# A change to a kernel

A Trainium2 kernel in raw Bass. Each change is traced through the code before it is run; then its result is given, and at the end why.

## The inputs

From the reference program:

~~~python
kernel_name = 'mk_conv_preact_d4_conv_nchw8_r2_9cd7cc'
~~~

The reference program's inputs, by name, type and shape:

~~~text
x: float32 [16, 8, 256, 256]
L1_conv_ln_gamma: float32 [128]
L1_conv_ln_beta: float32 [128]
L1_conv_in_proj_w: float32 [512, 128]
L1_conv_conv_w: float32 [256, 1, 4]
L1_conv_conv_b: float32 [256]
L1_conv_x_proj_w: float32 [72, 256]
L1_conv_dt_proj_w: float32 [256, 8]
L1_conv_dt_proj_b: float32 [256]
L1_conv_A_log: float32 [256, 32]
L1_conv_D: float32 [256]
L1_conv_out_proj_w: float32 [128, 256]
L2_conv_weight: float32 [8, 8, 3, 3]
L2_conv_bias: float32 [8]
L3_conv_weight: float32 [8, 8, 3, 3]
L3_conv_bias: float32 [8]
~~~

## The kernel

This version passes the check below. Parts that the changes do not touch are left out, as marked.

~~~python
from contextlib import ExitStack
import concourse.bass as bass
from concourse import mybir
F32 = mybir.dt.float32
BF16 = mybir.dt.bfloat16
ALU = mybir.AluOpType
ACT = mybir.ActivationFunctionType
P = 128
B, C, H, W = 16, 8, 256, 256
R = 4
TH, TW = H // R, W // R
L = TH * TW
BAND = H // (P // C)
NB = H // BAND
BANDS = BAND // R
T = 512
NC = L // T
TROWS = T // TW
CB = T // W
DI = 256
NH = DI // P
S = 32
DTR = 8
TAPS = 4
PAD = TAPS - 1
XR = 2 * S + DTR
ER = 2 * 3 * C
BORDER = -2.0
EPS = 1e-5
H_RING, HC_RING = 3, 3
AHEAD = 4
C_GROUP, C_RING = 1, 4
A_RING = 3
U_RING = 4
B_RING = 2
POOL_U = [0, 2, 6, 9, 11, 14, 17, 19, 24, 27]
DVE_U = [s for s in range(S) if s not in POOL_U]
ND, NP = len(DVE_U), len(POOL_U)
U_AHEAD = sum(s < U_RING for s in POOL_U)
LAG = 4
GS = 4
LOG_EXP = "natural_log_exp_and_others"
CENTER, VAR, OUT = 0, 3, (5, 5, 8)
X_AT, Z_AT = ((6, 6, 7, 7), (9, 9, 10, 10)), ((12,), (14,))
XPROJ, DT_AT = (17, 17), ((21,), (23,))
CENTERED, RSTD, SCALE, LAYER_NORM = 0, 2, 1, 4
COPY_X, COPY_Z, SILU, RESIDUAL = (7, 10), (11, 13), 14, 7
GATE, STORE_X2, BASE = 2, RESIDUAL + 1, 12
SPLIT_HI, SPLIT_REST, SPLIT_MID, SPLIT_LO, STORE_C, MOVE_PARTS = 16, 17, 18, 19, 18, 20
SPLUS_IN, SOFTPLUS, SUM_DT, DT_X, NEXT_G1 = (21, 23), 23, (23, 24), (25, 27), 30
PLACES = ((15, 16, 18, 19, 22), (24, 25, 26, 27, 28), (29, 30, 31, S + 1, S + 2))
CONV_AT = {}
for n, places in enumerate((((1, 0), (1, 1), (1, 2), (2, 0), (2, 1), (2, 2), (3, 0), (3, 1)),
                            ((4, 0), (4, 1), (4, 2), (5, 0), (5, 1), (5, 2), (6, 0), (7, 0)))):
    for k, (c, place) in enumerate(places):
        CONV_AT[n, k] = [c * S + s for s in PLACES[place]]
MEAN_AT = {"joint": (0, 23), "z1": (3, 30), "x1": (6, 24)}
VAR_AT = {"joint": (0, 26), "z1": (4, 1), "x1": (6, 27)}
DIL_SLOTS, ADD_DILATED, STORE_ROWS = (6, 9, 11, 13, 15), 18, 21
PAD_PARTS = 4
PAD_NORM = ("joint", "z1")
PADDED_AT = ((0, 28), (4, 3))
EDGES_AT = ((1, 0), (4, 8))
LOAD_Z = (0, STORE_X2 + 1)
RAW_STATS, Z_STATS = (0, 9), (0, 14)
X1_STATS = [(5, 24 + k) for k in range(NC - 1)] + [(6, 18)]
X1_LOADS = ([(5, BASE + 2 + n) for n in range(4)], [(6, BASE + 1)])
RAW_PIECES = 4
RAW_DMAS = RAW_PIECES + 2
RAW, Z0, Z1, X1 = range(4)
NORMS = {"raw_first": (RAW, RAW + 1), "x1_first": (X1, X1 + 1), "joint": (RAW, Z0 + 1), "z1": (Z1, Z1 + 1),
         "x1": (X1, X1 + 1), "z0_last": (Z0, Z0 + 1), "z1_last": (Z1, Z1 + 1)}
def tensor_extras(c, s):
    at_state = {("center", c): [CENTER], ("var", c): [VAR], ("out", c): OUT, ("xproj", c): XPROJ}
    for half in range(NH):
        at_state["x", c, half] = X_AT[half]
        at_state["z", c, half] = Z_AT[half]
        at_state["dt", c, half] = DT_AT[half]
    work = [(part, use) for use, states in at_state.items() for part, at in enumerate(states) if at == s]
    for (n, k), states in CONV_AT.items():
        work += [(part, ("conv", n, k)) for part, at in enumerate(states) if at == c * S + s]
    for name in MEAN_AT:
        if MEAN_AT[name] == (c, s):
            work.append((0, ("gn_mean", name)))
        if VAR_AT[name] == (c, s):
            work.append((0, ("gn_var", name)))
    return work
def n_parts(use):
    return {"x": TAPS, "conv": 5, "conv_last": 5, "out": NH + 1, "out_last": NH + 1, "xproj": NH}.get(use[0], 1)
def bank_of(use):
    return 0 if use[0] in ("center", "var", "x", "z", "xproj", "dt") else 1
FIRST_USES = [("gn_mean", "raw_first"), ("gn_var", "raw_first"), ("gn_mean", "x1_first"), ("gn_var", "x1_first"),
              ("center", -1), ("var", -1), ("x", -1, 0), ("x", -1, 1), ("z", -1, 0), ("z", -1, 1), ("xproj", -1),
              ("dt", -1, 0), ("dt", -1, 1)]
BODY_USES = [use for c in range(NC) for s in range(S) for part, use in tensor_extras(c, s)
             if part == n_parts(use) - 1]
LAST_USES = ([("out_last", 0), ("gn_mean", "z0_last"), ("gn_var", "z0_last")] + [("conv_last", 0, k) for k in range(NC)]
             + [("gn_mean", "z1_last"), ("gn_var", "z1_last")] + [("conv_last", 1, k) for k in range(NC)])
BY_BANK = [[[use for use in uses if bank_of(use) == bank] for uses in (FIRST_USES, BODY_USES, LAST_USES)]
           for bank in range(2)]
def build(nc, x, scan_w, conv_w, const, out):
    x1_dram = nc.dram_tensor("x1_dram", (C, TH, R, R, TW), F32, kind="Internal").ap()
    x2_dram = nc.dram_tensor("x2_dram", (TH, P, TW), F32, kind="Internal").ap()
    bc_dram = nc.dram_tensor("bc_dram", (2, 2 * S, T), F32, kind="Internal").ap()
    with ExitStack() as ctx:
        def sb(name, shape, dt=F32):
            return ctx.enter_context(nc.sbuf_tensor(name, shape, dt))
        def ps(name, shape):
            return ctx.enter_context(nc.psum_tensor(name, shape, F32))
        def sem(name):
            return ctx.enter_context(nc.semaphore(name))
        center_m = sb("center_m", [P, P])
        mean_m = sb("mean_m", [P, P])
        ident = sb("ident", [P, P])
        group_m = sb("group_m", [P, P])
        group_z = sb("group_z", [P, P])
        halo_keep = sb("halo_keep", [P, 4])
        select = sb("select", [3 * S, ND * P], BF16)
        w_x = sb("w_x", [P, TAPS, DI])
        w_z = sb("w_z", [P, DI])
        w_xp = sb("w_xp", [P, NH, XR])
# ... lines 122 to 133 left out
        raw = sb("raw", [P, BAND + 2, W])
        norm = sb("norm", [P, R + 2, W + 2])
        vmax = sb("vmax", [P, R, W + 2])
# ... lines 137 to 170 left out
        proj_ps = ps("proj_ps", [P, T])
# ... lines 172 to 181 left out
        proj_filled = sem("proj_ps_filled")
        proj_emptied = sem("proj_ps_emptied")
# ... lines 184 to 186 left out
        dil = sem("dilation_steps")
# ... lines 188 to 224 left out
        block = ctx.enter_context(nc.Block())
        def used(b, *use):
            first, body, last = BY_BANK[bank_of(use)]
            if use in first:
                return first.index(use) + 1
            if use in last:
                return len(first) + B * len(body) + last.index(use) + 1
            return b * len(body) + len(first) + body.index(use) + 1
        def read(b, *use):
            return used(b, *use) + 1
        def norm_number(b, name):
            if name in ("raw_first", "x1_first"):
                return ("raw_first", "x1_first").index(name)
            if name in ("z0_last", "z1_last"):
                return 2 + 3 * B + ("z0_last", "z1_last").index(name)
            return b * 3 + 2 + ("joint", "z1", "x1").index(name)
        def chunk(b, c, n=1):
            return (b * NC + (c + 1)) * n
        def state(b, c, s, n=1):
            return (b * (NC * S) + (c * S + s + 1 + AHEAD)) * n
        def start_ahead(engine, *semaphores, n=1):
            for semaphore in semaphores:
                engine.sem_inc(semaphore, AHEAD * n)
        def made_by_vector(b, c, s):
            return (b * NC + c) * ND + DVE_U.index(s) + 1 + AHEAD
        def made_by_pool(b, j):
            return b * (NC * NP) + j + 1 + AHEAD
        def pool_index(c, s):
            return c * NP + POOL_U.index(s)
        def b_loads(b, j):
            return (b * (NC * NP) + j) // B_RING * 16 + 16
        def kept_state(b, c, s):
            return b * ((NC - 1) * S) + (c * S + s + 1)
        def behind(c, s, n):
            at = c * S + s - n
            return at // S, at % S
        def ring_at(n, ring):
            whole = NC * S // ring * ring
            return n % ring if n < whole else n - whole
        def last_user(c, s, ring):
            n = c * S + s
            at = n - 1
            while ring_at(at % (NC * S), ring) != ring_at(n, ring):
                at -= 1
            return at
        def a_slot(s_at, half):
            n = s_at * NH + half
            return n % A_RING if n < UNITS - UNITS % A_RING else n - (UNITS - UNITS % A_RING)
        def a_free(b, c, s, half):
            n = (c * S + s) * NH + half
            slot, at = a_slot(c * S + s, half), n - 1
            while a_slot(at % UNITS // NH, at % NH) != slot:
                at -= 1
            return b * UNITS + at + 1 + AHEAD * NH
        def c_loads(b, c, k):
            return ((b * NC + c) * GROUPS + k) // C_RING * 16 + 16
        N_WEIGHTS = 33
        X1_DMAS = 2 * C
        UNITS, GROUPS = NC * S * NH, S // C_GROUP
        SETUP_V = 4 + NH + TAPS + 2 * (9 + 6)
        SETUP_P = 7
        DIL_AT = [4 + 6 * (k + 1) + 1 + (k == BANDS - 1) for k in range(BANDS)]
        DIL = DIL_AT[-1]
        @block.sync
        def _(sp):
            def load(dst, src):
                sp.dma_start(dst, src).then_inc(weights_in, 16)
# ... lines 292 to 321 left out
            def load_raw(image, piece):
                img = x[bass.ds(image, 1)].rearrange("o c (g r) w -> (o c g) (r w)", r=BAND)
                rows = BAND // RAW_PIECES
                sp.dma_start(raw[:, 1 + piece * rows:1 + (piece + 1) * rows, :],
                             img[:, piece * rows * W:(piece + 1) * rows * W]).then_inc(raw_in, 16)
                if piece == 0:
                    sp.dma_start(raw[1:P, 0:1, :], img[0:P - 1, (BAND - 1) * W:]).then_inc(raw_in, 16)
                    sp.dma_start(raw[0:P - 1, BAND + 1:, :], img[1:P, 0:W]).then_inc(raw_in, 16)
            def store_x1_rows(number, k):
                sp.wait_ge(dil, number * DIL + DIL_AT[k])
                sp.dma_start(x1_dram.rearrange("c (g l) r q w -> l (c g) r (q w)", l=BANDS)[k],
                             vmax[:, :, 0:W]).then_inc(x1_rows_out, 16)
            def load_x1(number, part, channels):
                if channels[0] == 0:
                    sp.wait_ge(x1_rows_out, number * (BANDS * 16) + BANDS * 16)
                rows = slice((NC - 1) * TROWS, TH) if part else slice(0, (NC - 1) * TROWS)
                for ch in channels:
                    sp.dma_start(x1[ch * R * R:(ch + 1) * R * R, :].rearrange("p (t w) -> p t w", w=TW)[:, rows],
                                 x1_dram[ch].rearrange("t r q w -> (r q) t w")[:, rows]).then_inc(x1_in, 16)
            def move_parts(b, c):
                sp.wait_ge(proj_emptied, read(b, "xproj", c))
                for k in range(3):
                    if k == 2:
                        sp.wait_ge(c_stored, chunk(b, c + 1, 16))
                    sp.dma_start(b_parts[k * S:(k + 1) * S, (c + 1) % 2, :], parts[:, k, :]).then_inc(parts_in, 16)
            def store_c(b, c):
                sp.wait_ge(hi_done, chunk(b, c + 1))
                sp.dma_start(bc_dram[(c + 1) % 2], bc_rows[0:2 * S, :]).then_inc(c_stored, 16)
            def load_c(b, c, k):
                if k >= C_RING:
                    sp.wait_ge(hc_done, state(b, c, (k - C_RING) * C_GROUP + C_GROUP - 1))
                first = S + k % GROUPS * C_GROUP
                rows = bc_dram[(c + k // GROUPS) % 2, first:first + C_GROUP, :]
                sp.dma_start(c_sb[:, k % C_RING], rows.partition_broadcast(P)).then_inc(c_in[k % C_RING], 16)
            def load_b(b, j):
                if j >= B_RING:
                    sp.wait_ge(pu_made, made_by_pool(b, j - B_RING))
                row = POOL_U[j % NP]
                sp.dma_start(b_sb[:, j % B_RING, :],
                             bc_dram[j // NP % 2, row:row + 1, :].partition_broadcast(P)).then_inc(b_in[j % B_RING], 16)
            def store_x2(b, use):
                c = use[1]
                sp.wait_ge(side_emptied, read(b, *use))
                if c == 1:
                    sp.wait_ge(z_in, b * (BANDS * 16) + BANDS * 16)
                at = (c - 1) % NC
                sp.dma_start(x2_dram[at * TROWS:(at + 1) * TROWS].rearrange("t p w -> p t w"),
                             x2[:, (c + 1) % 2].rearrange("p (t w) -> p t w", w=TW)).then_inc(x2_out, 16)
            def load_z(b, k):
                if k == 0:
                    sp.wait_ge(x2_out, chunk(b, 0, 16) + 16)
                sp.dma_start(z[k * C * R:(k + 1) * C * R, :].rearrange("p (g w) -> p g w", g=NB),
                             z_source(k)).then_inc(z_in, 16)
            def z_source(k):
                return x2_dram.rearrange("t p w -> t (p w)").rearrange("(g l) (m v) -> l m g v", l=BANDS, v=W)[k]
            def load_edge(b, n, k, conv="conv"):
                if k < 2:
                    sp.wait_ge(padded_done, (b * 2 + n) * PAD_PARTS + PAD_PARTS)
                else:
                    sp.wait_ge(side_filled, used(b, conv, n, k - 2))
                for dw in range(3):
                    sp.dma_start(edge[dw * C:(dw + 1) * C, k % 2, :].rearrange("p (g w) -> p g w", w=W),
                                 padded[P - C * R + R - 1:P:R, CB * k:CB * (k + 1), dw:dw + W]).then_inc(edge_in[k % 2], 16)
                    sp.dma_start(edge[(3 + dw) * C:(4 + dw) * C, k % 2, :].rearrange("p (g w) -> p g w", w=W),
                                 padded[0:C * R:R, CB * k + 2:CB * (k + 1) + 2, dw:dw + W]).then_inc(edge_in[k % 2], 16)
            def store_output(b, image, k, conv="conv"):
                sp.wait_ge(side_emptied, read(b, conv, 1, NC - 1))
                for r in range(R):
                    rows = raw[k * C * R + r:(k + 1) * C * R:R, 1:BAND + 1, :]
                    sp.dma_start(out_rows(image, k * R + r), rows).then_inc(stored, 16)
            def out_rows(image, r):
                return out[bass.ds(image, 1)].rearrange("o c (g r) w -> r (o c) g w", r=BAND)[r]
# ... lines 394 to 465 left out
        def _(pool):
            pool.memset(w_edge[0][:, :], 0.0).then_inc(edge_zero, 1)
            pool.memset(w_edge[1][:, :], 0.0).then_inc(edge_zero, 1)
            pool.memset(raw[:, :, :], 0.0).then_inc(setup_p, 1)
            pool.memset(padded[:, :, :], 0.0).then_inc(setup_p, 1)
            pool.memset(edge[:, :, :], 1.0).then_inc(setup_p, 1)
# ... lines 472 to 474 left out
            def scale_tokens(b, c):
                pool.wait_ge(rstd_done, chunk(b, c + 1))
                pool.tensor_tensor(cen[:, :], cen[:, :], rstd[:, :], ALU.mult).then_inc(scaled, 1)
            def softplus_sum(b, c, half):
                pool.wait_ge(ln_done, chunk(b, c + 1))
                pool.tensor_tensor(dt[:, (c + 1) % 2, half], xz[:, 0, half], xz[:, 1, half],
                                   ALU.add).then_inc(dt_done, 1)
            def dt_times_x(b, c, half):
                pool.wait_ge(dt_done, chunk(b, c + 1, NH) - (NH - 1 - half))
                pool.wait_ge(silu_done, chunk(b, c + 1))
                at = (c + 1) % 2
                pool.tensor_tensor(dtx[:, at, half], dt[:, at, half], xc[:, half], ALU.mult).then_inc(dtx_done, 1)
            def add_dilated(number, k):
                last = number * DIL + DIL_AT[k]
                pool.wait_ge(dil, last - 1)
                pool.tensor_tensor(vmax[:, :, 0:W].rearrange("p r (q w) -> p r q w", q=R),
                                   norm[:, 1:R + 1, 1:W + 1].rearrange("p r (w q) -> p r q w", q=R),
                                   raw[:, k * R + 1:(k + 1) * R + 1, :].rearrange("p r (w q) -> p r q w", q=R),
                                   ALU.add).then_inc(dil, 1)
            def make_u(b, c, s):
                j = pool_index(c, s)
                if s == POOL_U[0]:
                    pool.wait_ge(dtx_done, chunk(b, c, NH))
                pool.wait_ge(b_in[j % B_RING], b_loads(b, j))
                if c or s >= U_RING:
                    pool.wait_ge(h_done, state(b, *behind(c, s, U_RING), NH))
                pool.tensor_tensor(u_in[:, s % U_RING], dtx[:, c % 2],
                                   b_sb[:, j % B_RING:j % B_RING + 1, :].broadcast_to([P, NH, T]),
                                   ALU.mult).then_inc(pu_made, 1)
            for k in range(BANDS):
                add_dilated(0, k)
            scale_tokens(0, -1)
            for half in range(NH):
# ... lines 508 to 513 left out
                    make_u(0, 0, s)
            with pool.Fori(0, B) as b:
                for c in range(NC):
                    for s in range(S):
                        if s % C_GROUP == 0:
                            k = s // C_GROUP
                            pool.wait_ge(c_in[k % C_RING], c_loads(b, c, k))
                        pool.wait_ge(h_done, state(b, c, s, NH))
                        pool.wait_ge(summed, state(b, 0, last_user(c, s, HC_RING)))
                        pool.tensor_tensor(hc[:, ring_at(c * S + s, HC_RING)], h[:, ring_at(c * S + s, H_RING)],
                                           c_sb[:, s // C_GROUP % C_RING, s % C_GROUP:s % C_GROUP + 1, :].broadcast_to([P, NH, T]),
                                           ALU.mult).then_inc(hc_done, 1)
                        if s == SCALE:
                            scale_tokens(b, c)
                        for half in range(NH):
                            if s == SUM_DT[half]:
                                softplus_sum(b, c, half)
                            if s == DT_X[half]:
                                dt_times_x(b, c, half)
                        if (s + U_RING) % S in POOL_U:
                            make_u(b, *behind(c, s, -U_RING))
                        if 1 <= c <= BANDS and s == ADD_DILATED:
                            add_dilated(b + 1, c - 1)
        @block.scalar
        def _(act):
            act.preload_act_table_set(LOG_EXP)
            act.wait_ge(weights_in, N_WEIGHTS * 16)
            act.activation(a_neg[:, :], a_neg[:, :], ACT.Exp).then_inc(setup_a, 1)
            act.wait_ge(select_in, 16)
            for k, s in enumerate(DVE_U):
                made = act.activation(select[:, k * P:(k + 1) * P], x1[0:3 * S, s * P:(s + 1) * P], ACT.Copy)
            made.then_inc(setup_a, 1)
            act.wait_ge(setup_v, 1)
            def group_deviation(b, name):
                lo, hi = NORMS[name]
                at = norm_number(b, name) * GS
                act.wait_ge(side_filled, used(b, "gn_mean", name))
                act.activation(g_mean[:, lo:hi], side_ps[:, 0:hi - lo], ACT.Copy, scale=-1.0).then_inc(side_emptied, 1)
                act.wait_ge(side_emptied, read(b, "gn_mean", name))
                for n in range(lo, hi):
                    made = act.activation(g_dev[:, n:n + 1], mv[:, n, 0:1], ACT.Square, bias=g_mean[:, n:n + 1])
                made.then_inc(gs, 1)
                act.wait_ge(gs, at + 2)
                for n in range(lo, hi):
                    made = act.activation(g_var[:, n:n + 1], g_dev[:, n:n + 1], ACT.Identity, bias=mv[:, n, 1:2])
                made.then_inc(gs, 1)
            def group_rstd(b, name):
                lo, hi = NORMS[name]
                act.wait_ge(side_filled, used(b, "gn_var", name))
                act.activation(g_log[:, lo:hi], side_ps[:, 0:hi - lo], ACT.Ln, bias=eps_col[:, :]).then_inc(side_emptied, 1)
                act.wait_ge(side_emptied, read(b, "gn_var", name))
                act.activation(g_rstd[:, lo:hi], g_log[:, lo:hi], ACT.Exp, scale=-0.5).then_inc(ga, 1)
                act.wait_ge(ga, norm_number(b, name) + 1)
# ... lines 567 to 571 left out
                act.wait_ge(gs, norm_number(b, name) * GS + GS)
            def halo_scales(number):
                for side in range(2):
                    keep, fill = halo_keep[:, 2 * side:2 * side + 1], halo_keep[:, 2 * side + 1:2 * side + 2]
                    act.activation(halo[:, 2 * side:2 * side + 1], keep, ACT.Identity,
                                   scale=g_rstd[:, RAW:RAW + 1]).then_inc(dil, 1)
                    act.activation(halo[:, 2 * side + 1:2 * side + 2], keep, ACT.Identity, bias=fill,
                                   scale=g_shift[:, RAW:RAW + 1]).then_inc(dil, 1)
            def centered(b, c):
                act.wait_ge(proj_filled, used(b, "center", c))
                act.wait_ge(c_stored, chunk(b, c, 16))
                act.activation(cen[:, :], proj_ps[:, :], ACT.Copy)
                act.activation(sq[:, :], proj_ps[:, :], ACT.Square).then_inc(proj_emptied, 1)
            def token_rstd(b, c):
                act.wait_ge(proj_filled, used(b, "var", c))
                act.activation(rstd[:, :], proj_ps[:, :], ACT.Ln, bias=eps_col[:, :]).then_inc(proj_emptied, 1)
                act.wait_ge(proj_emptied, read(b, "var", c))
                act.activation(rstd[:, :], rstd[:, :], ACT.Exp, scale=-0.5).then_inc(rstd_done, 1)
            def layer_norm(b, c):
                if (c + 1) % NC:
                    act.activation(u_ln[:, 0:PAD], u_ln[:, T:T + PAD], ACT.Copy).then_inc(carry_u, 1)
                else:
                    act.memzero(u_ln[:, 0:PAD]).then_inc(carry_u, 1)
                act.wait_ge(carry_u, chunk(b, c + 1))
                act.wait_ge(scaled, chunk(b, c + 1))
                act.activation(u_ln[:, PAD:], cen[:, :], ACT.Identity, bias=beta[:, :],
                               scale=gamma[:, :]).then_inc(u_done, 1)
            def copy_x(b, c, half):
                act.wait_ge(proj_filled, used(b, "x", c, half))
                act.activation(xz[:, 0, half], proj_ps[:, :], ACT.Identity,
                               bias=conv_bias[:, half:half + 1]).then_inc(proj_emptied, 1)
            def copy_z(b, c, half):
                act.wait_ge(proj_filled, used(b, "z", c, half))
                act.activation(xz[:, 1, half], proj_ps[:, :], ACT.Copy).then_inc(proj_emptied, 1)
            def silus(b, c):
                act.wait_ge(proj_emptied, read(b, "z", c, NH - 1))
                act.activation(xc[:, :, :], xz[:, 0], ACT.Silu)
                act.activation(zs[:, (c + 1) % 2], xz[:, 1], ACT.Silu).then_inc(silu_done, 1)
                act.preload_act_table_set(LOG_EXP)
            def split_hi(b, c):
                act.wait_ge(proj_filled, used(b, "xproj", c))
                act.activation(dt_rows[2 * S:XR, :], proj_ps[2 * S:XR, :], ACT.Copy)
                act.activation(bc_rows[0:2 * S, :], proj_ps[0:2 * S, :], ACT.Copy)
                act.activation(parts[:, 0, :], proj_ps[0:S, :], ACT.Copy).then_inc(hi_done, 1)
            def split_mid(b, c):
                act.wait_ge(rest_done, chunk(b, c + 1))
                act.activation(parts[:, 1, :], proj_ps[0:S, :], ACT.Copy).then_inc(mid_done, 1)
            def softplus_in(b, c, half):
                act.wait_ge(proj_filled, used(b, "dt", c, half))
                act.activation(xz[:, 0, half], proj_ps[:, :], ACT.Abs, bias=dt_bias[:, half:half + 1])
                act.activation(xz[:, 1, half], proj_ps[:, :], ACT.Relu,
                               bias=dt_bias[:, half:half + 1]).then_inc(proj_emptied, 1)
            def softplus_log(b, c):
                act.wait_ge(proj_emptied, read(b, "dt", c, NH - 1))
                act.activation(xz[:, 0], xz[:, 0], ACT.Exp, scale=-1.0).then_inc(exp_done, 1)
                act.wait_ge(exp_done, chunk(b, c + 1))
                act.activation(xz[:, 0], xz[:, 0], ACT.Ln, bias=1.0).then_inc(ln_done, 1)
            def make_decay(b, c, s):
                if s == 0:
                    act.wait_ge(dt_done, chunk(b, c, NH))
                for half in range(NH):
                    act.wait_ge(h_done, a_free(b, c, s, half))
                    at = half * S + s
                    act.activation(a_ps[:, a_slot(c * S + s, half)], dt[:, c % 2, half], ACT.Exp,
                                   scale=a_neg[:, at:at + 1]).then_inc(a_made, 1)
            def keep(b, c, s):
                act.wait_ge(h_done, state(b, c, s, NH))
                act.activation(carry[:, :, s:s + 1], h[:, ring_at(c * S + s, H_RING), :, T - 1:T], ACT.Copy).then_inc(kept, 1)
            def normed(kind, dst, src):
                return act.activation(dst, src, ACT.Identity, bias=g_shift[:, kind:kind + 1],
                                      scale=g_rstd[:, kind:kind + 1])
            def normalise_band(number, k):
                act.wait_ge(dil, number * DIL + 4 + 6 * k + (k > 0))
                first, last = (1 if k == 0 else 0), (R + 1 if k == BANDS - 1 else R + 2)
                normed(RAW, norm[:, first:last, 1:W + 1], raw[:, k * R + first:k * R + last, :]).then_inc(dil, 1)
                if k in (0, BANDS - 1):
                    side, row = (0, 0) if k == 0 else (1, R + 1)
                    act.activation(norm[:, row:row + 1, 1:W + 1], raw[:, k * R + row:k * R + row + 1, :], ACT.Identity,
                                   bias=halo[:, 2 * side + 1:2 * side + 2],
                                   scale=halo[:, 2 * side:2 * side + 1]).then_inc(dil, 1)
            def residual(b, use):
                c = use[1]
                act.wait_ge(side_filled, used(b, *use))
                act.activation(x2[:, (c + 1) % 2], side_ps[:, :], ACT.Copy).then_inc(side_emptied, 1)
            def copy_conv(b, use):
                _, n, k = use
                act.wait_ge(side_filled, used(b, *use))
                if use == ("conv", 1, 0):
                    act.wait_ge(dil, (b + 1) * DIL + DIL)
                block_z = z[:, k * T:(k + 1) * T].rearrange("p (g q w) -> p g q w", g=CB, q=R)
                block_o = raw[:, 1 + CB * k:1 + CB * (k + 1), :].rearrange("p g (w q) -> p g q w", q=R)
                act.activation(block_o if n else block_z, side_ps[:, :].rearrange("p (g w q) -> p g q w", g=CB, q=R),
                               ACT.Copy).then_inc(side_emptied, 1)
            def make_base(b, c):
                act.wait_ge(x2_out, chunk(b, c, 16) + 16)
                at = (c + 1) % NC
                act.activation(x2[:, at % 2], x1[:, at * T:(at + 1) * T], ACT.Identity, bias=g_shift[:, X1:X1 + 1],
                               scale=base_scale[:, :]).then_inc(base_done, 1)
            def make_g1(b, c):
                at = (c + 2) % NC
                act.wait_ge(proj_filled, used(b, "center", c))
                normed(X1, g1[:, :], x1[:, at * T:(at + 1) * T]).then_inc(g1_done, 1)
            def pad(b, n, part):
                rows = NB // PAD_PARTS
                first = part * rows
                normed(Z0 + n, padded[:, 1 + first:1 + first + rows, 1:W + 1].rearrange("p g (w q) -> p g q w", q=R),
                       z[:, first * W:(first + rows) * W].rearrange("p (g q w) -> p g q w", g=rows, q=R)
                       ).then_inc(padded_done, 1)
            group_deviation(0, "raw_first")
            group_rstd(0, "raw_first")
            halo_scales(0)
            for k in range(BANDS):
                normalise_band(0, k)
            group_deviation(0, "x1_first")
# ... lines 686 to 703 left out
            with act.Fori(0, B) as b:
                make_decay(b, 0, 0)
                for c in range(NC):
                    for s in range(S):
                        if s + 1 < S or c + 1 < NC:
                            make_decay(b, *behind(c, s, -1))
                        if (c or s) and (c < NC - 1 or s == 0):
                            keep(b, *behind(c, s, 1))
                        if s == CENTERED:
# ... lines 713 to 724 left out
                        if s == SILU:
                            silus(b, c)
                        if s == SPLIT_HI:
                            split_hi(b, c)
                        if s == SPLIT_MID:
                            split_mid(b, c)
                        if s == SOFTPLUS:
                            softplus_log(b, c)
                        for name in VAR_AT:
                            if MEAN_AT[name] == (c, s):
                                group_deviation(b, name)
                            if VAR_AT[name] == (c, s):
                                group_rstd(b, name)
                                if name == "joint":
                                    halo_scales(b + 1)
                        for n in range(2):
                            part = c * S + s - PADDED_AT[n][0] * S - PADDED_AT[n][1]
                            if 0 <= part < PAD_PARTS:
                                pad(b, n, part)
                        if 1 <= c <= BANDS and s == DIL_SLOTS[0]:
                            normalise_band(b + 1, c - 1)
                        if s == RESIDUAL:
                            residual(b, ("out", c))
                        for (n, k), states in CONV_AT.items():
                            if states[-1] == c * S + s:
                                copy_conv(b, ("conv", n, k))
                        if s == BASE:
                            make_base(b, c)
                        if s == NEXT_G1:
                            make_g1(b, c)
            residual(B, ("out_last", 0))
            for n, name in enumerate(("z0_last", "z1_last")):
                group_deviation(B, name)
                group_rstd(B, name)
                for part in range(PAD_PARTS):
                    pad(B, n, part)
                for k in range(NC):
                    copy_conv(B, ("conv_last", n, k))
        @block.tensor
        def _(pe):
            pe.wait_ge(weights_in, N_WEIGHTS * 16)
            pe.wait_ge(setup_v, SETUP_V)
            pe.wait_ge(setup_a, 2)
            pe.wait_ge(setup_p, SETUP_P)
            def take_scratch(b, *use):
                pe.wait_ge(proj_emptied if bank_of(use) == 0 else side_emptied, used(b, *use))
            def group_product(b, name, rhs):
                lo, hi = NORMS[name]
                for n in range(lo, hi):
                    mm = pe.matmul(side_ps[:, n - lo:n - lo + 1], (group_z if n in (Z0, Z1) else group_m)[:, :],
                                   rhs(n), start=True, stop=True, skip_group_check=True)
                mm.then_inc(side_filled, 1)
            def group_mean(b, name):
                pe.wait_ge(gs, norm_number(b, name) * GS + 1)
                take_scratch(b, "gn_mean", name)
                group_product(b, name, lambda n: mv[:, n, 0:1])
            def group_var(b, name):
                pe.wait_ge(gs, norm_number(b, name) * GS + 3)
                take_scratch(b, "gn_var", name)
                group_product(b, name, lambda n: g_var[:, n:n + 1])
            def center(b, c):
                pe.wait_ge(g1_done, chunk(b, c + 1))
                take_scratch(b, "center", c)
                pe.matmul(proj_ps[:, :], center_m[:, :], g1[:, :], start=True, stop=True).then_inc(proj_filled, 1)
            def variance(b, c):
                take_scratch(b, "var", c)
                pe.matmul(proj_ps[:, :], mean_m[:, :], sq[:, :], start=True, stop=True).then_inc(proj_filled, 1)
            def project_x(b, c, half, tap):
                if tap == 0:
                    pe.wait_ge(u_done, chunk(b, c + 1))
                    take_scratch(b, "x", c, half)
                mm = pe.matmul(proj_ps[:, :], w_x[:, tap, half * P:(half + 1) * P], u_ln[:, tap:tap + T],
                               start=(tap == 0), stop=(tap == TAPS - 1), skip_group_check=True)
                if tap == TAPS - 1:
                    mm.then_inc(proj_filled, 1)
            def project_z(b, c, half):
                take_scratch(b, "z", c, half)
                pe.matmul(proj_ps[:, :], w_z[:, half * P:(half + 1) * P], u_ln[:, PAD:],
                          start=True, stop=True).then_inc(proj_filled, 1)
            def x_proj(b, c, half):
                if half == 0:
                    pe.wait_ge(silu_done, chunk(b, c + 1))
                    take_scratch(b, "xproj", c)
                mm = pe.matmul(proj_ps[0:XR, :], w_xp[:, half, :], xc[:, half],
                               start=(half == 0), stop=(half == NH - 1), skip_group_check=True)
                if half == NH - 1:
                    mm.then_inc(proj_filled, 1)
            def dt_proj(b, c, half):
                pe.wait_ge(hi_done, chunk(b, c + 1))
                take_scratch(b, "dt", c, half)
                pe.matmul(proj_ps[:, :], w_dt[2 * S:XR, half * P:(half + 1) * P], dt_rows[2 * S:XR, :],
                          start=True, stop=True).then_inc(proj_filled, 1)
            def out_proj(b, use, half):
                c = use[1]
                if half == 0:
                    pe.wait_ge(gated, chunk(b, c))
                    take_scratch(b, *use)
                if half < NH:
                    pe.matmul(side_ps[:, :], w_out[:, half, :], zs[:, (c + 1) % 2, half],
                              start=(half == 0), stop=False, skip_group_check=True)
                else:
                    pe.matmul(side_ps[:, :], ident[:, :], x2[:, (c + 1) % 2],
                              start=False, stop=True, skip_group_check=True).then_inc(side_filled, 1)
            def sum_states(b, c, s):
                pe.wait_ge(hc_done, state(b, c, s))
                if s == 0:
                    pe.wait_ge(gated, chunk(b, c))
                    for half in range(NH):
                        pe.matmul(y_ps[:, half], d_diag[:, half, :], xc[:, half],
                                  start=True, stop=False, skip_group_check=True)
                for half in range(NH):
                    mm = pe.matmul(y_ps[:, half], ident[:, :], hc[:, ring_at((c * S + s) % (NC * S), HC_RING), half],
                                   start=False, stop=(s == S - 1), skip_group_check=True)
                mm.then_inc(summed, 1)
            def convolve(b, use, part):
                _, n, k = use
                if part == 0:
                    pe.wait_ge(padded_done, (b * 2 + n) * PAD_PARTS + PAD_PARTS)
                    take_scratch(b, *use)
                if part < 3:
                    pe.matmul(side_ps[:, :].rearrange("p (g w) -> p g w", w=W), w_main[n][:, part, :],
                              padded[:, 1 + CB * k:1 + CB * (k + 1), part:part + W],
                              start=(part == 0), stop=False, skip_group_check=True)
                elif part == 3:
                    pe.matmul(side_ps[:, :].rearrange("p (g w q) -> p g w q", g=CB, q=R), ident[:, :],
                              z[:, k * T:(k + 1) * T].rearrange("p (g q w) -> p g w q", g=CB, q=R),
                              start=False, stop=False, skip_group_check=True)
                else:
                    pe.wait_ge(edge_in[k % 2], b * (NC * 6 * 16) + ((n * NC + k) // 2 + 1) * (6 * 16))
                    pe.matmul(side_ps[:, :], w_edge[n][:, :], edge[0:ER + 1, k % 2, :],
                              start=False, stop=True, skip_group_check=True).then_inc(side_filled, 1)
            def extra(b, part, use):
                name, *at = use
                if name in ("conv", "conv_last"):
                    convolve(b, use, part)
                elif name in ("out", "out_last"):
                    out_proj(b, use, part)
                elif name == "x":
                    project_x(b, *at, part)
                elif name == "xproj":
                    x_proj(b, *at, part)
                else:
                    {"center": center, "var": variance, "z": project_z, "dt": dt_proj,
                     "gn_mean": group_mean, "gn_var": group_var}[name](b, *at)
            for half in range(NH):
                mm = pe.matmul(y_ps[:, half], ident[:, :], hc[:, 0, half], start=True, stop=False,
                               skip_group_check=True)
            for use in FIRST_USES:
                for part in range(n_parts(use)):
                    extra(0, part, use)
            start_ahead(pe, b_cast)
            with pe.Fori(0, B) as b:
                for c in range(NC):
                    pe.wait_ge(parts_in, chunk(b, c, 3 * 16))
                    for s in range(S):
                        if s in DVE_U:
                            k = DVE_U.index(s)
                            pe.wait_ge(u_made, made_by_vector(b, c, s) - 1)
                            pe.matmul(b_ps[:, :], select[:, k * P:(k + 1) * P], b_parts[:, c % 2, :],
                                      start=True, stop=True).then_inc(b_cast, 1)
                        sum_states(b, *behind(c, s, LAG))
                        for part, use in tensor_extras(c, s):
                            extra(b, part, use)
# ... lines 888 to 893 left out
        def _(dve):
            steps = 0
            def own(ins):
                nonlocal steps
                steps += 1
                ins.then_inc(setup_v, 1)
                dve.wait_ge(setup_v, steps)
# ... lines 901 to 903 left out
            own(dve.tensor_scalar(a_neg[:, :], a_neg[:, :], -1.0, None, ALU.mult))
            for k in reversed(range(TAPS)):
                own(dve.tensor_tensor(w_x[:, k, :], w_x[:, 0, :], norm[:, k, 0:DI], ALU.mult))
            for half in range(NH):
# ... lines 908 to 922 left out
            def partition_stats(kind, k, src):
                return dve.bn_stats(stats[:, kind, k, :], src)
            def raw_stats(k):
                return partition_stats(RAW, k, raw[:, 1 + 2 * k:3 + 2 * k, :].rearrange("p a w -> p (a w)"))
            def z_stats(kind, k):
                return partition_stats(kind, k, z[:, k * T:(k + 1) * T])
            def x1_stats(k):
                return partition_stats(X1, k, x1[:, k * T:(k + 1) * T])
            def group_local(b, name):
                lo, hi = NORMS[name]
                dve.wait_ge(st, norm_number(b, name) + 1)
                dve.memset(spare[:, :], 0.0)
                for n in range(lo, hi):
                    last = dve.bn_aggr(mv[:, n, :], stats[:, n, :, :])
                last.then_inc(gs, 1)
            def dilate(number, k, step):
                at = 4 + 6 * k + (k > 0) + (k in (0, BANDS - 1)) + step + 1
                dve.wait_ge(dil, number * DIL + at - 1)
                row = R // 2 * ((step - 1) % 2)
                wide, tall = norm[:, row:row + R // 2, :], vmax[:, row:row + R // 2, 0:W]
                if step <= 2:
                    if k and step == 1:
                        dve.wait_ge(x1_rows_out, number * (BANDS * 16) + k * 16)
                    rows_of_3 = bass.AP(wide.tensor, wide.offset, [*wide.ap, (W + 2, 3)])
                    ins = dve.tensor_reduce(vmax[:, row:row + R // 2, :], rows_of_3, mybir.AxisListType.X, ALU.max)
                else:
                    columns_of_3 = bass.AP(tall.tensor, tall.offset, [*tall.ap, (1, 3)])
                    ins = dve.tensor_reduce(norm[:, 1 + row:1 + row + R // 2, 1:W + 1], columns_of_3,
                                            mybir.AxisListType.X, ALU.max)
                ins.then_inc(dil, 1)
            def conv_stats(b, use):
                k = use[2]
                dve.wait_ge(side_emptied, read(b, *use))
                last = z_stats(Z1, k)
                if k == NC - 1:
                    last.then_inc(st, 1)
            def make_u(b, c, s):
                if s == DVE_U[0]:
                    dve.wait_ge(dtx_done, chunk(b, c, NH))
                dve.wait_ge(b_cast, made_by_vector(b, c, s))
                if c or s >= U_RING:
                    dve.wait_ge(h_done, state(b, *behind(c, s, U_RING), NH))
                dve.tensor_tensor(u_in[:, s % U_RING], dtx[:, c % 2],
                                  b_ps[:, :].unsqueeze(1).broadcast_to([P, NH, T]), ALU.mult).then_inc(u_made, 1)
# ... lines 967 to 981 left out
            def split_rest(b, c):
                dve.wait_ge(hi_done, chunk(b, c + 1))
                dve.tensor_tensor(proj_ps[0:S, :], proj_ps[0:S, :], parts[:, 0, :], ALU.subtract).then_inc(rest_done, 1)
            def split_lo(b, c):
                dve.wait_ge(mid_done, chunk(b, c + 1))
                dve.tensor_tensor(parts[:, 2, :], proj_ps[0:S, :], parts[:, 1, :], ALU.subtract).then_inc(proj_emptied, 1)
            def gate(b, c):
                dve.wait_ge(summed, state(b, *behind(c, 0, 1)))
                dve.tensor_tensor(zs[:, (c + 1) % 2], y_ps[:, :, :], zs[:, (c + 1) % 2],
                                  ALU.mult).then_inc(gated, 1)
# ... lines 992 to 1010 left out
            with dve.Fori(0, B) as b:
                if 0 in DVE_U:
                    make_u(b, 0, 0)
                for c in range(NC):
                    for s in range(S):
# ... lines 1016 to 1029 left out
                        if c == Z_STATS[0] and 0 <= s - Z_STATS[1] < NC:
                            if s == Z_STATS[1]:
                                dve.wait_ge(z_in, (b + 1) * BANDS * 16)
                            last = z_stats(Z0, s - Z_STATS[1])
                            if s - Z_STATS[1] == NC - 1:
# ... lines 1035 to 1051 left out
            gate(B, 0)
            dve.wait_ge(z_in, (B + 1) * BANDS * 16)
            for k in range(NC):
                last = z_stats(Z0, k)
# ... lines 1056 to 1061 left out
def tables():
# ... lines 1063 to 1066 left out
    select = np.tile(np.kron(np.eye(S), np.ones((1, P))), (3, 1))
# ... lines 1068 to 1077 left out
def kernel(x, L1_conv_ln_gamma, L1_conv_ln_beta, L1_conv_in_proj_w, L1_conv_conv_w, L1_conv_conv_b,
# ... lines 1079 to 1083 left out
    def column(a):
        return np.asarray(a).reshape(-1, 1)
# ... lines 1086 to 1095 left out
    for n, (w, bias) in enumerate(((L2_conv_weight, L2_conv_bias), (L3_conv_weight, L3_conv_bias))):
        w = np.asarray(w)
        by_tap = w.transpose(1, 2, 3, 0).reshape(C, 9 * C)
        convs[f"main{n}"] = np.tile(np.repeat(by_tap, R, axis=0), (BANDS, 1))
        convs[f"above{n}"] = w[:, :, 0, :].transpose(2, 1, 0).reshape(3 * C, C)
        convs[f"below{n}"] = w[:, :, 2, :].transpose(2, 1, 0).reshape(3 * C, C)
        convs[f"bias{n}"] = np.tile(np.repeat(np.asarray(bias), R), BANDS).reshape(1, P)
    nc = bacc.Bacc("TRN2", target_bir_lowering=False, num_devices=1)
    arrays = {}
    def give(name, a):
        a = np.ascontiguousarray(a)
        arrays[name] = a
        return nc.dram_tensor(name, a.shape, mybir.dt.from_np(a.dtype), kind="ExternalInput").ap()
# ... lines 1109 to 1112 left out
    out = nc.dram_tensor("out", (B, C, H, W), F32, kind="ExternalOutput").ap()
# ... lines 1114 to 1116 left out
~~~

## The check

Each version is built for the chip and then run in the instruction-level simulator with its race detector on. The run must end, and the outputs must be finite and agree with the reference within bounds. A version can fail by a data race, a semaphore race, a deadlock, NaN or inf, wrong values, a read of memory that it has not written, or a refusal by the build. The simulator fills memory that was never written with NaN and refuses most reads of bytes that still belong to an earlier tile. The race detector takes semaphore waits and drains, with what follows from them, as order. Queue order serves between TensorE's matmuls and transposes, except in the row-tile case below; on another engine it does not order a compute instruction's write after an earlier compute instruction's read, whatever the distance. It also counts as data races, when nothing orders them, two engines on one PSUM bank and 32-partition quadrant, reads included; two matmuls from different row tiles of one tiling mode into one bank and quadrant; and two Pool instructions in which different Q7 cores both read or both write the same 16 partitions, the cores being counted from each operand's start partition. A wait on an engine's compute instruction covers its earlier compute instructions. Most reads of SBUF or PSUM bytes last written under another tensor's name are refused, padding included.

## Change 1, to the kernel above

~~~diff
--- before.py
+++ after.py
@@ -56,7 +56,7 @@
         CONV_AT[n, k] = [c * S + s for s in PLACES[place]]
 MEAN_AT = {"joint": (0, 23), "z1": (3, 30), "x1": (6, 24)}
 VAR_AT = {"joint": (0, 26), "z1": (4, 1), "x1": (6, 27)}
-DIL_SLOTS, ADD_DILATED, STORE_ROWS = (6, 9, 11, 13, 15), 18, 21
+DIL_SLOTS, ADD_DILATED, DILATED_OUT, STORE_ROWS = (6, 9, 11, 13, 15), ((26, 27), (29, 30)), (26, 29), 31
 PAD_PARTS = 4
 PAD_NORM = ("joint", "z1")
 PADDED_AT = ((0, 28), (4, 3))
@@ -76,6 +76,8 @@
         at_state["x", c, half] = X_AT[half]
         at_state["z", c, half] = Z_AT[half]
         at_state["dt", c, half] = DT_AT[half]
+        if 1 <= c <= BANDS:
+            at_state["dilated", c - 1, half] = ADD_DILATED[half]
     work = [(part, use) for use, states in at_state.items() for part, at in enumerate(states) if at == s]
     for (n, k), states in CONV_AT.items():
         work += [(part, ("conv", n, k)) for part, at in enumerate(states) if at == c * S + s]
@@ -86,9 +88,9 @@
             work.append((0, ("gn_var", name)))
     return work
 def n_parts(use):
-    return {"x": TAPS, "conv": 5, "conv_last": 5, "out": NH + 1, "out_last": NH + 1, "xproj": NH}.get(use[0], 1)
+    return {"x": TAPS, "conv": 5, "conv_last": 5, "out": NH + 1, "out_last": NH + 1, "xproj": NH, "dilated": 2}.get(use[0], 1)
 def bank_of(use):
-    return 0 if use[0] in ("center", "var", "x", "z", "xproj", "dt") else 1
+    return 0 if use[0] in ("center", "var", "x", "z", "xproj", "dt", "dilated") else 1
 FIRST_USES = [("gn_mean", "raw_first"), ("gn_var", "raw_first"), ("gn_mean", "x1_first"), ("gn_var", "x1_first"),
               ("center", -1), ("var", -1), ("x", -1, 0), ("x", -1, 1), ("z", -1, 0), ("z", -1, 1), ("xproj", -1),
               ("dt", -1, 0), ("dt", -1, 1)]
@@ -532,8 +534,6 @@
                                 dt_times_x(b, c, half)
                         if (s + U_RING) % S in POOL_U:
                             make_u(b, *behind(c, s, -U_RING))
-                        if 1 <= c <= BANDS and s == ADD_DILATED:
-                            add_dilated(b + 1, c - 1)
         @block.scalar
         def _(act):
             act.preload_act_table_set(LOG_EXP)
@@ -649,6 +649,15 @@
                     act.activation(norm[:, row:row + 1, 1:W + 1], raw[:, k * R + row:k * R + row + 1, :], ACT.Identity,
                                    bias=halo[:, 2 * side + 1:2 * side + 2],
                                    scale=halo[:, 2 * side:2 * side + 1]).then_inc(dil, 1)
+            def copy_dilated(number, k, half):
+                act.wait_ge(proj_filled, used(number - 1, "dilated", k, half))
+                rows = slice(half * R // 2, (half + 1) * R // 2)
+                out = act.activation(vmax[:, rows, 0:W].rearrange("p r (q w) -> p r q w", q=R),
+                                     proj_ps[:, :].rearrange("p (r w q) -> p r q w", q=R, r=R // 2), ACT.Copy)
+                out.then_inc(proj_emptied, 1)
+                if half == NH - 1:
+                    act.wait_ge(proj_emptied, read(number - 1, "dilated", k, half))
+                    act.sem_inc(dil, 1)
             def residual(b, use):
                 c = use[1]
                 act.wait_ge(side_filled, used(b, *use))
@@ -743,6 +752,8 @@
                                 pad(b, n, part)
                         if 1 <= c <= BANDS and s == DIL_SLOTS[0]:
                             normalise_band(b + 1, c - 1)
+                        if 1 <= c <= BANDS and s in DILATED_OUT:
+                            copy_dilated(b + 1, c - 1, DILATED_OUT.index(s))
                         if s == RESIDUAL:
                             residual(b, ("out", c))
                         for (n, k), states in CONV_AT.items():
@@ -814,6 +825,17 @@
                 take_scratch(b, "dt", c, half)
                 pe.matmul(proj_ps[:, :], w_dt[2 * S:XR, half * P:(half + 1) * P], dt_rows[2 * S:XR, :],
                           start=True, stop=True).then_inc(proj_filled, 1)
+            def add_dilated(number, k, half, part):
+                rows = half * R // 2 + 1
+                if part == 0:
+                    pe.wait_ge(dil, number * DIL + DIL_AT[k] - 1)
+                    take_scratch(number - 1, "dilated", k, half)
+                    pe.matmul(proj_ps[:, :].rearrange("p (r w) -> p r w", w=W), ident[:, :],
+                              norm[:, rows:rows + R // 2, 1:W + 1], start=True, stop=False, skip_group_check=True)
+                else:
+                    pe.matmul(proj_ps[:, :].rearrange("p (r w) -> p r w", w=W), ident[:, :],
+                              raw[:, k * R + rows:k * R + rows + R // 2, :],
+                              start=False, stop=True, skip_group_check=True).then_inc(proj_filled, 1)
             def out_proj(b, use, half):
                 c = use[1]
                 if half == 0:
@@ -863,6 +885,8 @@
                     project_x(b, *at, part)
                 elif name == "xproj":
                     x_proj(b, *at, part)
+                elif name == "dilated":
+                    add_dilated(b + 1, *at, part)
                 else:
                     {"center": center, "var": variance, "z": project_z, "dt": dt_proj,
                      "gn_mean": group_mean, "gn_var": group_var}[name](b, *at)
~~~

### Trace

1. Diff in order.
 - Constants: `ADD_DILATED` becomes `((26, 27), (29, 30))`, `DILATED_OUT = (26, 29)` is new, `STORE_ROWS` moves from 21 to 31.
 - `tensor_extras`: adds the use `("dilated", c - 1, half)` for c in 1..BANDS.
 - `n_parts`, `bank_of`: "dilated" has 2 parts and lives in bank 0, that is `proj_ps`, with `proj_filled` and `proj_emptied`.
 - Pool loop: `add_dilated(b + 1, c - 1)` at s == 18 is removed. The prologue calls stay.
 - ACT: `copy_dilated` reads `proj_ps`, writes `vmax`, increments `proj_emptied`, then `dil`. It is called in the loop.
 - PE: `add_dilated` multiplies `ident` with `norm` and `raw` into `proj_ps`. `extra` dispatches it.

2. Constants by hand. BAND = 256 // 16 = 16, BANDS = 4, TW = 64, L = 4096, NC = 8, S = 32. `DIL_AT` = [4+6+1, 4+12+1, 4+18+1, 4+24+1+1] = [11, 17, 23, 30], so DIL = 30. Per band: one normalise, four dilates, one add; bands 0 and 3 add one edge normalise; the halo gives 4. The total is 4 + 7 + 6 + 6 + 7 = 30, unchanged by the move, since `copy_dilated` increments `dil` once, at half 1.

3. Does the scratch numbering stay consistent? `BODY_USES` records a use at its last part: dt half 1 at 23, dilated half 0 at 27, half 1 at 30, then center of the next chunk at 0. PE takes the bank in the same order: first parts at 26 and 29. Each new use gives one `proj_filled` (part 1) and one `proj_emptied` (the copy). `take_scratch` waits for the previous reader: softplus_in half 1 for half 0, the half 0 copy for half 1. The counts agree, and `used` is recomputed for all other uses.

4. Are the operands legal and the shapes right? `norm[:, rows:rows+2, 1:W+1]` and `raw[:, k*4+rows : +2, :]` are [128, 2, 256], 512 fp32 columns, one bank. With half = 0 rows = 1, with half = 1 rows = 3, matching `norm` rows 1..4 and `raw` rows k*R+1..k*R+4 of the Pool version. The first matmul has start=True, the second adds onto it, as the Trainium skill's PSUM page states for `first_mm` and a following matmul. The copy permutes (r w q) to p r q w, so the values match the Pool form.

5. ACT at s = 26 waits for PE's matmul at s = 27. Does that already form a cycle? ACT issued `make_decay` for state 27 at the head of s = 26. State 27 is in `POOL_U`, so PE has no `u_made` wait there; `sum_states` wants hc of state 23, which depends on decay 23. For half 1, ACT at 29 waits for PE at 30, which needs u of state 29 (freed by h of 25) and hc of 26. Decays up to 30 are already issued. Conv part 0 at PE s = 29 wants the side bank emptied by `copy_conv` at ACT s = 28, earlier in ACT order. At (3, 30), `gn_mean` stands after the dilated part in `work`. No cycle arises here.

6. Are `vmax` accesses ordered? PE part 0 waits for `dil` at `DIL_AT[k] - 1`, after the fourth dilate step, which reads `vmax` and writes `norm`. The copy waits on `proj_filled` from PE, so it follows those reads. Before `act.sem_inc(dil, 1)`, ACT waits for its own `proj_emptied` at half 1, which covers half 0. SP's `store_x1_rows` waits on `dil`, and the next band's `dilate` step 1 waits on `x1_rows_out`. That chain orders the `vmax` accesses.

7. Who waits for the last increment of `dil`, now that it comes later and from ACT? `normalise_band(number, k)` waits for 4 + 6k + (k > 0): k = 1 gives 11, k = 2 gives 17, k = 3 gives 23. These are at s = 6 of the following chunk, after s = 29 of the previous one, so they are met.

8. The other waiter on ACT is in `copy_conv`: `if use == ("conv", 1, 0): act.wait_ge(dil, (b + 1) * DIL + DIL)`. `CONV_AT[1, 0]` comes from place (4, 0): PLACES[0] = (15, 16, 18, 19, 22), so its states are 143, 144, 146, 147, 150. `states[-1] == c * S + s` holds at 150, that is c = 4, s = 22. Band 3 is handled at c - 1 = 3, so also in chunk 4.

9. Run b = 0. The prologue leaves `dil` at 30. Halo at (0, 26) brings 34. Band 0 at c = 1 ends at 41, band 1 at 47, band 2 at 53. In c = 4: two normalises at s = 6 give 55, four dilates give 59. At s = 22 ACT waits for `dil` >= 1 * 30 + 30 = 60. The sixtieth increment is `act.sem_inc(dil, 1)` in `copy_dilated(1, 3, 1)`, called at c = 4, s = 29 on the same ACT queue, behind that wait.

10. Can another increment supply it? Pool's loop call, formerly at c = 4, s = 18, is gone. `halo_scales(b + 1)` next comes in the following trip, also on ACT. All `dilate` steps for number 1 wait on exact counts and are spent at 59. The sync side increments other semaphores. So ACT stops at s = 22; decays past state 23 are never issued, the scan starves, and Pool and PE follow.

11. Remaining place: SP's store at slot 31 waits on `dil` from ACT s = 29; for bands 0 to 2 that is met, and for band 3 it merely joins the stall. Hidden DVE and SP lines do not add to `dil` in any printed form that could break it; `DIL` itself leaves no spare count.

12. Weighing: the numbering, shapes and `vmax` ordering hold through chunks 1 to 3 of the first trip. The wait at (4, 22) on a count that the same queue delivers at (4, 29) is certain on every schedule and is met in the first trip. The forecast is a hang.

Verdict before the run: it deadlocks (chance of passing: 2 in 100).

### Result

The version deadlocked.

~~~text
DeadlockException: Deadlock detected!
simulate(): machine quiescent with 12 timeline(s) still parked — deadlock:
  Core 0: DVE waits for ACT, ACT waits for DVE.
  The program has branches, so an instruction said to be still to come may never run.
  Core 0: DVE is stuck at I-18036 (TensorScalarPtr, kernel.py:1004): decay (Sem148) is 312 and must be >= 313. ACT I-7412 (Activation, kernel.py:635) adds 1 on each pass of its loop, and ACT is stuck in that loop at I-10051; 511 more instructions would add to it.
  Core 0: ACT is stuck at I-10051 (Activation, kernel.py:672): dilation_steps (Sem111) is 59 and must be >= 60. DVE I-15773 (TensorReduce, kernel.py:971) adds 1 on each pass of its loop, and DVE is stuck in that loop at I-18036; 29 more instructions would add to it.
  Core 0: PL is stuck at I-5179 (TensorTensor, kernel.py:482): dt_ln (Sem135) is 5 and must be >= 6. ACT I-7824 (Activation, kernel.py:628) adds 1 on each pass of its loop, and ACT is stuck in that loop at I-10051; 7 more instructions would add to it.
  Core 0: SP is stuck at I-1194 (DMACopy, kernel.py:362): state_input_by_pool
~~~

## Trying a fix

Step 9 holds: ACT stuck with `dilation_steps` at 59, needing 60, is `copy_conv` waiting before its own `copy_dilated`. DVE's `decay` 312 and Pool's `dt_ln` 5 follow; SP's line is cut. Blocks 0 and 1 need only bands 0 to 2 finished; block 2 can take the full wait.

~~~diff
--- before.py
+++ after.py
@@ -667,4 +667,6 @@
                 act.wait_ge(side_filled, used(b, *use))
                 if use == ("conv", 1, 0):
+                    act.wait_ge(dil, (b + 1) * DIL + DIL_AT[BANDS - 2])
+                if use == ("conv", 1, 2):
                     act.wait_ge(dil, (b + 1) * DIL + DIL)
                 block_z = z[:, k * T:(k + 1) * T].rearrange("p (g q w) -> p g q w", g=CB, q=R)
~~~

Blocks 0 and 1 write `raw` rows 1 to 4, while band 3 reads rows 12 to 17. Their wait is for 53, met in chunk 3. Block 2 is copied at (5, 2), after ACT's sixtieth increment at (4, 29), so the full wait is met and guards the remaining rows. The chief risk is a fault hidden behind the hang, such as a left-out SP line that relied on the old slots; the printed orders show none. Chance of passing: 85 in 100.

The patched version passed the check.

The run confirms that the hang is gone; no chip ran the patched version. The patch cures the fault. At the full wait, ACT has already issued the last increment, so no printed overlap is given up, and no other printed wait needs mending. The try's "Blocks 0 and 1 need only bands 0 to 2 finished" asks too much: of the four bands, only 0 and 1 read rows 1 to 4.

## Why change 1 failed

The deciding rule comes from the code: a queue cannot pass a wait that only its own later instruction satisfies. Before the change Pool supplied this increment at state 18, from another queue, so ACT's wait at state 22 both could be met and ordered its writes to `raw` after Pool's read.

A chip would hang too: the debugging page of the Trainium skill lists unsatisfiable semaphore waits as a cause of hangs.

The trace in hindsight. The trace's forecast of a hang was right. Steps 8 to 10 decided it, and they hold. The recount gives `DIL_AT` = 11, 17, 23, 30, states 143 to 150 for the convolution, and 41, 47, 53 after bands 0 to 2.

The slots of the dilate steps (step 9) and of SP's store (step 11) rest on left-out lines. Steps 3 to 6 cleared numbering, shapes, scratch order and `vmax` order; the failing run stops too early to settle them for later chunks, but the patched version keeps those lines and passes.

To carry over. When an increment moves from one engine's queue to another's, find every wait for that count on the new queue and check that it stands after the increment in program order.
